# A change to a kernel

A Trainium2 kernel in raw Bass. Each change is traced through the code before it is run; then its result is given, and at the end why.

## The inputs

From the reference program:

~~~python
kernel_name = 'mk_early_fusion_d2_tok_img768_r4_f1f5f2'
~~~

The reference program's inputs, by name, type and shape:

~~~text
x: float32 [16, 3, 96, 96]
txt: float32 [16, 512, 192]
L0_tok_ln_w: float32 [3, 96, 96]
L0_tok_ln_b: float32 [3, 96, 96]
L0_tok_conv_w: float32 [3, 3, 1, 1]
L0_tok_conv_b: float32 [3]
L0_tok_proj_w: float32 [192, 768]
L0_tok_proj_b: float32 [192]
L0_tok_pos_emb: float32 [1, 36, 192]
L0_attn_W_qkv: float32 [192, 576]
L0_attn_W_proj: float32 [192, 192]
L0_attn_b_proj: float32 [192]
L0_attn_proj_mat: float32 [44, 16]
L0_ffn_Wqk: float32 [192, 384]
L0_ffn_bqk: float32 [384]
L0_ffn_Wv: float32 [3, 192, 64]
L0_ffn_bv: float32 [3, 64]
L0_ffn_conv_w: float32 [64, 1, 3]
L0_ffn_conv_b: float32 [64]
L0_ffn_glob: float32 [4, 64]
L0_ffn_pos_bias: float32 [64, 64]
L0_ffn_Wg1: float32 [192, 32]
L0_ffn_bg1: float32 [32]
L0_ffn_Wg2: float32 [32, 3]
L0_ffn_bg2: float32 [3]
L0_ffn_Wp: float32 [192, 192]
L0_ffn_bp: float32 [192]
L1_attn_wq: float32 [192, 192]
L1_attn_bq: float32 [192]
L1_attn_wk: float32 [192, 192]
L1_attn_bk: float32 [192]
L1_attn_wv: float32 [192, 192]
L1_attn_bv: float32 [192]
L1_attn_wo: float32 [192, 192]
L1_attn_bo: float32 [192]
L1_attn_th1_w: float32 [12, 12]
L1_attn_th1_b: float32 [12]
L1_attn_th2_w: float32 [12, 12]
L1_attn_th2_b: float32 [12]
L1_ffn_Ws: float32 [192, 9]
L1_ffn_bs: float32 [9]
L1_ffn_W1: float32 [9, 192, 768]
L1_ffn_b1: float32 [9, 768]
L1_ffn_W2: float32 [9, 768, 192]
L1_ffn_b2: float32 [9, 192]
~~~

## The kernel

This version passes the check below. Parts that the changes do not touch are left out, as marked.

~~~python
from contextlib import ExitStack
import concourse.bass as bass
from concourse import mybir
from concourse.alu_op_type import AluOpType as ALU
ACT = mybir.ActivationFunctionType
AX = mybir.AxisListType
F32, I32, U32 = mybir.dt.float32, mybir.dt.int32, mybir.dt.uint32
B = 16
IMG, PATCH, CH = 96, 16, 3
SIDE = IMG // PATCH
NPATCH = SIDE * SIDE
PIX = CH * PATCH * PATCH
NTXT = 512
N = NPATCH + NTXT
R = 110
T = 5
NP = R * T
LAST = N - R * (T - 1)
D = 192
C = 96
KC = D // C
H = 12
# ... lines 23 to 28 left out
E1 = 9
FF = 768
FC = FF // 128
SL = 128
SLOT_TILES = (B * N + E1 * (SL - 1)) // SL
# ... lines 34 to 43 left out
SB = 3
PC = 64
NC = D // PC
HG = H // 4
# ... lines 48 to 54 left out
class Signal:
    def __init__(self, nc, name, per, primed=False):
        self.sem, self.per, self.first = nc.alloc_semaphore(name), per, int(primed)
    def prime(self, eng):
        eng.sem_inc(self.sem, self.per)
    def now(self, turn, k):
        return turn * self.per + (self.first * self.per + k)
    def before(self, turn, k):
        assert self.first and k >= 1
        return turn * self.per + k
class Count:
    def __init__(self, nc, name, first=0):
        self.sem, self.first = nc.alloc_semaphore(name), first
    def prime(self, eng):
        eng.sem_inc(self.sem, self.first)
# ... lines 70 to 80 left out
def stand(k, eng):
    eng.sem_inc(k.passed, 1)
# ... lines 83 to 86 left out
def row(v):
    return v.rearrange("(a n) -> a n", a=1)
def setup(k, A):
    nc = k.nc
    k.X = nc.alloc_sbuf_tensor("X", [R, B * T, D], F32)
# ... lines 92 to 95 left out
    k.PS = nc.alloc_psum_tensor("PS", [128, 8, 512], F32)
# ... lines 97 to 123 left out
def patch_tokens(k, A):
    nc, X, PS = k.nc, k.X, k.PS
    KP = PIX // 128
    with ExitStack() as ctx:
        def sb(name, shape):
            return ctx.enter_context(nc.sbuf_tensor(name, shape, F32))
# ... lines 130 to 147 left out
        w_in = nc.alloc_semaphore("tk_w_in")
# ... lines 149 to 152 left out
        NW = 16 * 7
        with nc.Block() as block:
            @block.sync
            def _(sp):
                sp.dma_start(projT[:], A["tok_proj_wT"].rearrange("(q p) n -> p q n", p=128)).then_inc(w_in, 16)
                sp.dma_start(cw[:], row(A["L0_tok_conv_w"].rearrange("o c y x -> (o c y x)"))
                             .broadcast_to([128, CH * CH])).then_inc(w_in, 16)
                sp.dma_start(cb[:], row(A["L0_tok_conv_b"]).broadcast_to([128, CH])).then_inc(w_in, 16)
                sp.dma_start(pb[:], row(A["L0_tok_proj_b"]).broadcast_to([NPATCH, D])).then_inc(w_in, 16)
# ... lines 162 to 164 left out
                sp.wait_ge(w_in, NW)
# ... lines 166 to 180 left out
            def _(dve):
                dve.memset(cbw[:], 0.0).then_inc(copied, 1)
                dve.wait_ge(w_in, NW)
# ... lines 184 to 188 left out
                for c in range(CH):
                    w = weff[:, 2 * c:2 * c + 2, :]
                    for o in range(CH):
                        s = cw[:, o * CH + c:o * CH + c + 1]
                        p = projT[:, 2 * o:2 * o + 2, :]
                        if o == 0:
                            dve.tensor_scalar(w, p, s, None, ALU.mult).then_inc(copied, 1)
                        else:
                            dve.scalar_tensor_tensor(w, p, s, w, ALU.mult, ALU.add).then_inc(copied, 1)
# ... lines 198 to 212 left out
        added = Signal(nc, "tk_added", 1, primed=True)
        with nc.Block() as block:
            @block.vector
            def _(dve):
                added.prime(dve)
                with dve.Fori(0, B) as b:
# ... lines 219 to 242 left out
                    dve.sem_inc(added.sem, 1)
# ... lines 244 to 250 left out
            def _(pe):
                with pe.Fori(0, B) as b:
# ... lines 253 to 262 left out
                    pe.wait_ge(added.sem, added.before(b, 1))
# ... lines 264 to 267 left out
class Norm:
# ... lines 269 to 271 left out
        def sb(n, shape):
            return ctx.enter_context(nc.sbuf_tensor(name + n, shape, F32))
# ... lines 274 to 285 left out
    def dve(self, dve, b):
# ... lines 287 to 299 left out
        dve.wait_ge(self.turned.sem, self.turned.before(b, 3))
        for t in range(T):
            dve.tensor_scalar(self.xn[:, t, :], k.X[:, b * T + t, :], self.mv[:, t, 0:1], self.rstd[:, t:t + 1],
                              ALU.subtract, ALU.mult).then_inc(self.xn_ready.sem, 1)
# ... lines 304 to 307 left out
        PS, ident = self.k.PS, self.k.ident
# ... lines 309 to 316 left out
        PS, W = self.k.PS, (T - 1) * R
# ... lines 318 to 325 left out
def performer(k, A):
    nc, X, PS, ident = k.nc, k.X, k.PS, k.ident
    outer = ExitStack()
    def keep(name, shape):
        return outer.enter_context(nc.sbuf_tensor(name, shape, F32))
# ... lines 331 to 336 left out
    with ExitStack() as ctx:
        feat = ctx.enter_context(nc.sbuf_tensor("pf_feat", [C, HM], F32))
        wT = ctx.enter_context(nc.sbuf_tensor("pf_wT", [C, 2, KC, D], F32))
        w_in, z, tr, cp, ml = (nc.alloc_semaphore("pf_" + n) for n in ("w_in", "z", "tr", "cp", "ml"))
        HC = H // KC
        NW = 16 * (3 + HC)
        with nc.Block() as block:
            @block.sync
            def _(sp):
                sp.dma_start(wqkv[:], chunked(A["L0_attn_W_qkv"])).then_inc(w_in, 16)
                sp.dma_start(wp[0:C], chunked(A["L0_attn_W_proj"])).then_inc(w_in, 16)
                sp.dma_start(wp[C:C + 1, KC - 1, :], row(A["L0_attn_b_proj"])).then_inc(w_in, 16)
# ... lines 349 to 351 left out
                sp.wait_ge(w_in, NW)
# ... lines 353 to 365 left out
            def _(pe):
                pe.wait_ge(w_in, NW)
# ... lines 368 to 382 left out
    with ExitStack() as ctx:
# ... lines 384 to 387 left out
        with nc.Block() as block:
# ... lines 389 to 403 left out
            def _(act):
                with act.Fori(0, B) as b:
                    act.wait_ge(reduced.sem, reduced.before(b, T))
                    nm.act(act, b)
            @block.tensor
            def _(pe):
                nm.turned.prime(pe)
                with pe.Fori(0, B) as b:
                    pe.wait_ge(reduced.sem, reduced.before(b, T))
                    nm.pe(pe, b)
                    pe.wait_ge(nm.xT_ready.sem, nm.xT_ready.now(b, 3))
                    for t in range(T):
                        p = 3 + 2 * (t % 2)
                        pe.wait_ge(reduced.sem, reduced.now(b, t - 1) if t >= 2 else reduced.before(b, T - 1 + t))
# ... lines 418 to 422 left out
    with nc.Block() as block:
        r, g = nc.alloc_semaphore("pf_r"), nc.alloc_semaphore("pf_g")
        @block.vector
        def _(dve):
            dve.tensor_reduce(mx[:, 0:1], kmax[:], AX.X, ALU.max).then_inc(r, 1)
            dve.wait_ge(g, 1)
            dve.tensor_scalar(nstab[:], mx[:, 1:2], -1.0, None, ALU.mult).then_inc(r, 1)
        @block.gpsimd
        def _(pool):
            pool.wait_ge(r, 1)
            pool.partition_all_reduce(mx[:, 1:2], mx[:, 0:1], 128, bass.bass_isa.ReduceOp.max).then_inc(g, 1)
    RATIO, EPS, HC = M ** -0.5, 1e-4, H // KC
    with ExitStack() as ctx:
        def sb(name, shape):
            return ctx.enter_context(nc.sbuf_tensor("pf_" + name, shape, F32))
# ... lines 438 to 451 left out
        ready = nc.alloc_semaphore("pf_ready")
# ... lines 453 to 474 left out
        yprod = Signal(nc, "pf_y", T)
        added = Signal(nc, "pf_added", T, primed=True)
        def by_head(a):
            return a.rearrange("p c (h m) -> p c h m", m=M)
        with nc.Block() as block:
            @block.gpsimd
            def _(pool):
# ... lines 482 to 491 left out
                with pool.Fori(0, B) as b:
                    nm.pool(pool, b)
                    for t in range(T):
# ... lines 495 to 499 left out
                        pool.tensor_scalar(f[:, p], e[:, p], EPS, RATIO, ALU.add, ALU.mult).then_inc(kf.sem, 1)
                    for t in range(T):
# ... lines 502 to 508 left out
                        pool.tensor_scalar(f[:, p], e[:, p], EPS, RATIO, ALU.add, ALU.mult).then_inc(qf.sem, 1)
            @block.vector
            def _(dve):
# ... lines 512 to 514 left out
                with dve.Fori(0, B) as b:
                    nm.dve(dve, b)
                    step = Chain(dve, dvk, b)
                    for t in range(T):
# ... lines 519 to 523 left out
                        dve.tensor_tensor(by_head(e[:, p]), by_head(PS[0:R, 3 * p:3 * p + 2, 0:HM]),
                                          diag[:, p, :].rearrange("p (c h) -> p c h", c=KC).unsqueeze(3)
                                          .broadcast_to([R, KC, HC, M]), ALU.subtract).then_inc(kexp_in.sem, 1)
# ... lines 527 to 540 left out
                    for t in range(T):
# ... lines 542 to 551 left out
                        dve.tensor_tensor(by_head(e[:, p]), by_head(PS[0:R, 0:2, 0:HM]),
                                          diag[:, p, :].rearrange("p (c h) -> p c h", c=KC).unsqueeze(3)
                                          .broadcast_to([R, KC, HC, M]), ALU.subtract).then_inc(qexp_in.sem, 1)
# ... lines 555 to 557 left out
                        dve.tensor_tensor(o[:].rearrange("p (h d) -> p h d", d=HD), on[:, :, 0:HD],
                                          z[:].unsqueeze(2).broadcast_to([R, H, HD]), ALU.mult).then_inc(o_ready.sem, 1)
                        dve.wait_ge(yprod.sem, yprod.now(b, t + 1))
                        dve.tensor_tensor(X[:, b * T + t, :], PS[0:R, 7, 0:D], X[:, b * T + t, :], ALU.add) \
                           .then_inc(added.sem, 1)
                    step.end()
            @block.scalar
            def _(act):
                HALF = 0.125 ** 0.5
                with act.Fori(0, B) as b:
                    act.wait_ge(added.sem, added.before(b, T))
# ... lines 569 to 597 left out
            def _(pe):
# ... lines 599 to 601 left out
                with pe.Fori(0, B) as b:
                    pe.wait_ge(added.sem, added.before(b, T))
# ... lines 604 to 634 left out
                    for t in range(T):
# ... lines 636 to 664 left out
                        ins.then_inc(yprod.sem, 1)
    outer.close()
def gated_attention(k, A):
    nc, X, PS, ident = k.nc, k.X, k.PS, k.ident
# ... lines 669 to 671 left out
    with ExitStack() as ctx:
        def sb(name, shape):
            return ctx.enter_context(nc.sbuf_tensor("ga_" + name, shape, F32))
# ... lines 675 to 681 left out
        w_in = nc.alloc_semaphore("ga_w_in")
        NW = 16 * (4 * 2 + 2 * E0 + 2 + 2 + 2 + 2)
        GROUPS = [(0, 128, 0), (D, 128, 128), (128, 64, 256), (D + 128, 64, 320)]
        def load(sp):
            for src, n, dst in GROUPS:
                sp.dma_start(wqk[0:C, :, dst:dst + n], chunked(A["L0_ffn_Wqk"])[:, :, src:src + n]).then_inc(w_in, 16)
                sp.dma_start(wqk[C:C + 1, KC - 1, dst:dst + n], row(A["L0_ffn_bqk"])[:, src:src + n]).then_inc(w_in, 16)
            for e in range(E0):
                sp.dma_start(wv[0:C, :, e * HD0:(e + 1) * HD0], chunked(A["L0_ffn_Wv"][e])).then_inc(w_in, 16)
                sp.dma_start(wv[C:C + 1, KC - 1, e * HD0:(e + 1) * HD0], row(A["L0_ffn_bv"][e])).then_inc(w_in, 16)
            sp.dma_start(wg1[0:C], chunked(A["L0_ffn_Wg1"])).then_inc(w_in, 16)
            sp.dma_start(wg1[C:C + 1, KC - 1, :], row(A["L0_ffn_bg1"])).then_inc(w_in, 16)
            sp.dma_start(wg2[0:HID], A["L0_ffn_Wg2"]).then_inc(w_in, 16)
            sp.dma_start(wg2[HID:HID + 1], row(A["L0_ffn_bg2"])).then_inc(w_in, 16)
            sp.dma_start(wp[0:C], chunked(A["L0_ffn_Wp"])).then_inc(w_in, 16)
            sp.dma_start(wp[C:C + 1, KC - 1, :], row(A["L0_ffn_bp"])).then_inc(w_in, 16)
            sp.dma_start(cw[:], A["L0_ffn_conv_w"].rearrange("d a w -> d (a w)")).then_inc(w_in, 16)
            sp.dma_start(cb[:], A["L0_ffn_conv_b"].rearrange("(d a) -> d a", a=1)).then_inc(w_in, 16)
            sp.wait_ge(w_in, NW)
# ... lines 701 to 722 left out
        ready = nc.alloc_semaphore("ga_ready")
# ... lines 724 to 746 left out
        yprod = Signal(nc, "ga_y", T)
        added = Signal(nc, "ga_added", T, primed=True)
# ... lines 749 to 755 left out
        with nc.Block() as block:
# ... lines 757 to 772 left out
            def _(dve):
                added.prime(dve)
                dve.wait_ge(ready, 5)
                dve.wait_ge(w_in, NW)
                with dve.Fori(0, B) as b:
# ... lines 778 to 787 left out
                    dve.scalar_tensor_tensor(qc[:, 0:N], q01[0:HD0, 2:N + 2], cw[:, 2:3], qc[:, 0:N],
                                             ALU.mult, ALU.add).then_inc(conv.sem, 1)
# ... lines 790 to 822 left out
                    for i in range(NU + 5):
                        if i < NU:
                            dve.wait_ge(score.sem, score.now(b, i + 1))
                            step(dve.tensor_reduce(nmx[:, i:i + 1], scores(i), AX.X, ALU.max, negate=True))
                            dve.tensor_scalar(nmx[:, i:i + 1], nmx[:, i:i + 1], SCALE, None, ALU.mult).then_inc(bias.sem, 1)
# ... lines 828 to 834 left out
                        if 0 <= u < NU:
# ... lines 836 to 838 left out
                            dve.tensor_scalar(comb[:, u // E0 % 2, e * HD0:(e + 1) * HD0], PS[0:R, 6, 0:HD0],
                                              rw[:, u:u + 1], None, ALU.mult).then_inc(combined.sem, 1)
                        if last_of_tile(i - 4):
                            t = (i - 4) // E0
                            dve.wait_ge(yprod.sem, yprod.now(b, t + 1))
                            dve.tensor_tensor(X[:, b * T + t, :], PS[0:R, 7, 256:256 + D], X[:, b * T + t, :], ALU.add) \
                               .then_inc(added.sem, 1)
                    step.end()
            @block.scalar
            def _(act):
                with act.Fori(0, B) as b:
                    act.wait_ge(added.sem, added.before(b, T))
# ... lines 851 to 886 left out
            def _(pe):
                nm.turned.prime(pe)
                pe.wait_ge(ready, 5)
                pe.wait_ge(w_in, NW)
                xT = nm.xT
                with pe.Fori(0, B) as b:
                    pe.wait_ge(added.sem, added.before(b, T))
# ... lines 894 to 921 left out
                    for i in range(NU + 5):
# ... lines 923 to 958 left out
                        if last_of_tile(i - 3):
                            t = (i - 3) // E0
                            pe.wait_ge(combined.sem, combined.now(b, i - 2))
                            if t >= 1:
                                pe.wait_ge(added.sem, added.now(b, t))
# ... lines 964 to 966 left out
                        if last_of_tile(i - 4):
# ... lines 968 to 972 left out
                            ins.then_inc(yprod.sem, 1)
def talking_heads(k, A):
    nc, X, PS, ident = k.nc, k.X, k.PS, k.ident
    HALF, HK = NP // 2, N // 2
    outer = ExitStack()
    def keep(name, shape):
        return outer.enter_context(nc.sbuf_tensor("th_" + name, shape, F32))
# ... lines 980 to 985 left out
    b2 = keep("b2", [128, HG])
    one = keep("one", [128, HG])
    ones = keep("ones", [R, 1])
    mix = keep("mix", [MR, H, QH])
    with ExitStack() as ctx:
# ... lines 991 to 993 left out
        w_in, z, cp, wz = (nc.alloc_semaphore("th_" + n) for n in ("w_in", "z", "cp", "wz"))
        NW = 16 * (4 * NC + 4 + 8 * H + 1)
        with nc.Block() as block:
            @block.sync
            def _(sp):
                for c in range(NC):
                    for a in range(2):
                        sp.dma_start(wq[0:C, :, c, a, :], chunked(A["attn1_wqT"])[:, :, c * PC:(c + 1) * PC]).then_inc(w_in, 16)
                        sp.dma_start(wq[C:C + 1, KC - 1, c, a, :], row(A["L1_attn_bq"])[:, c * PC:(c + 1) * PC]).then_inc(w_in, 16)
                for w, n in ((wk, "k"), (wv, "v")):
                    sp.dma_start(w[0:C], chunked(A[f"attn1_w{n}T"])).then_inc(w_in, 16)
                    sp.dma_start(w[C:C + 1, KC - 1, :], row(A["L1_attn_b" + n])).then_inc(w_in, 16)
# ... lines 1006 to 1011 left out
                for h in range(H):
                    for s in range(2):
                        p = s * 64 + h * QH
                        sp.dma_start(th2[p:p + QH, :], A["attn1_th2_wT"][h:h + 1].broadcast_to([QH, H])).then_inc(w_in, 16)
                        sp.dma_start(b1[p:p + QH, :], row(A["L1_attn_th1_b"])[:, h:h + 1].broadcast_to([QH, 1])).then_inc(w_in, 16)
                    sp.dma_start(b2[h % 4 * 32:h % 4 * 32 + HD, h // 4:h // 4 + 1],
                                 row(A["L1_attn_th2_b"])[:, h:h + 1].broadcast_to([HD, 1])).then_inc(w_in, 16)
                    sp.dma_start(wo[h % 4 * 32:h % 4 * 32 + HD, h // 4, :], A["attn1_woT"][h * HD:(h + 1) * HD, :]).then_inc(w_in, 16)
                sp.dma_start(wo[HD:HD + 1, 0, :], row(A["L1_attn_bo"])).then_inc(w_in, 16)
                sp.wait_ge(w_in, NW)
            @block.gpsimd
            def _(pool):
# ... lines 1024 to 1026 left out
                pool.memset(b2[:], 0.0).then_inc(wz, 1)
# ... lines 1028 to 1039 left out
            def _(dve):
                dve.wait_ge(w_in, NW)
                dve.wait_ge(z, 5)
                dve.tensor_reduce(d2[:], d3[:].rearrange("p h n -> p n h"), AX.X, ALU.add).then_inc(cp, 1)
                dve.tensor_scalar(th1[:], th1[:], HD ** -0.5, None, ALU.mult).then_inc(cp, 1)
                dve.wait_ge(cp, 2)
                dve.tensor_tensor(mix[:], th2[:].unsqueeze(2).broadcast_to([MR, H, QH]),
                                  d2[:].unsqueeze(1).broadcast_to([MR, H, QH]), ALU.mult).then_inc(cp, 1)
    with ExitStack() as ctx:
        def sb(name, shape):
            return ctx.enter_context(nc.sbuf_tensor("th_" + name, shape, F32))
# ... lines 1051 to 1063 left out
        ready = nc.alloc_semaphore("th_ready")
# ... lines 1065 to 1077 left out
        mixed = Count(nc, "th_mixed", SB)
# ... lines 1079 to 1083 left out
        yprod = Signal(nc, "th_y", T)
        added = Signal(nc, "th_added", T, primed=True)
        with nc.Block() as block:
# ... lines 1087 to 1120 left out
            def scale_mix(dve, b, g, i):
                n, p = b * NTILE + g * QG, i % SB
                dve.wait_ge(prob.sem, prob.at(n, i + 1))
                dve.wait_ge(mixed.sem, mixed.at(n, i + 1 - SB))
                dve.reciprocal(rs[:, p:p + 1], rs[:, p:p + 1]).then_inc(dvu.sem, 1)
                dve.wait_ge(dvu.sem, dvu.at(n, i + 1))
                dve.tensor_scalar(mixn[:, p], mix[:], rs[:, p:p + 1], None, ALU.mult).then_inc(scaled.sem, 1)
            def keep_values(dve, b, g, nq):
# ... lines 1129 to 1132 left out
                stand(k, dve)
                dve.tensor_tensor(oT[:, 2, bass.ds(g * GQ, nq)], PS[:, MB + 1, VO:VO + nq],
                                  shift[:, 2:3].broadcast_to([128, nq]), ALU.add).then_inc(summed.sem, 1)
            @block.vector
            def _(dve):
                added.prime(dve)
                dve.wait_ge(ready, 4)
                with dve.Fori(0, B) as b:
# ... lines 1141 to 1148 left out
                    dve.tensor_tensor(shift[:], PS[:, VPB + 2, 0:HG], b2[:], ALU.mult).then_inc(shifted.sem, 1)
# ... lines 1150 to 1165 left out
                    for t in range(T):
                        dve.wait_ge(yprod.sem, yprod.now(b, t + 1))
                        dve.tensor_tensor(X[:, b * T + t, :], PS[0:R, t, 0:D], X[:, b * T + t, :], ALU.add) \
                           .then_inc(added.sem, 1)
            def exponentials(act, b, g, i):
                n, p = b * NTILE + g * QG, i % SB
                act.wait_ge(bias.sem, bias.at(n, i + 1))
                act.wait_ge(mixed.sem, mixed.at(n, i + 1 - SB))
                act.activation(P[:, p, 0:N].rearrange("p (a n) -> p a n", a=2), PS[0:MR, 2 * p:2 * p + 2, 0:HK], ACT.Exp,
                               bias=nb[:, p:p + 1], accum_out=rs[:, p:p + 1]).then_inc(prob.sem, 1)
            def keep_mixed(act, b, g, i, nq):
                n = b * NTILE + g * QG
                act.wait_ge(mixed.sem, mixed.at(n, i + 1))
# ... lines 1179 to 1181 left out
            def _(act):
                prob.prime(act)
                p2copy.prime(act)
                with act.Fori(0, B) as b:
                    act.wait_ge(added.sem, added.before(b, T))
# ... lines 1187 to 1213 left out
            def mixing(pe, b, g, i):
# ... lines 1215 to 1224 left out
                ins.then_inc(mixed.sem, 1)
# ... lines 1226 to 1236 left out
            def _(pe):
                nm.turned.prime(pe)
                score.prime(pe)
                mixed.prime(pe)
                summed.prime(pe)
                pe.wait_ge(ready, 4)
                xT = nm.xT
                with pe.Fori(0, B) as b:
                    pe.wait_ge(added.sem, added.before(b, T))
# ... lines 1246 to 1269 left out
                    for hg in range(HG):
                        for t in range(T):
                            ins = pe.matmul(PS[:, VPB + 2, hg:hg + 1], v[0:rows(t), t, 4 * hg:4 * hg + 4, :], ones[0:rows(t), :],
# ... lines 1273 to 1287 left out
                    for t in range(T):
                        for c in range(HG):
                            ins = pe.matmul(PS[0:R, t, 0:D], oT[:, c, t * R:(t + 1) * R], wo[:, c, :], start=c == 0, stop=c == HG - 1)
                        ins.then_inc(yprod.sem, 1)
    outer.close()
def experts(k, A):
    nc, X, PS = k.nc, k.X, k.PS
    HALF = NP // 2
    NT = B * T
    tokens = nc.dram_tensor("ex_tokens", (NT * R, D), F32, kind="Internal").ap()
    listed = nc.dram_tensor("ex_listed", (SLOT_TILES * SL, 1), F32, kind="Internal").ap()
    outputs = nc.dram_tensor("ex_outputs", (SLOT_TILES * SL, D), F32, kind="Internal").ap()
    with ExitStack() as outer:
        def keep(name, shape, dt=F32):
            return outer.enter_context(nc.sbuf_tensor("ex_" + name, shape, dt))
        prob = keep("prob", [R, NT])
        rest = keep("rest", [R, NT])
# ... lines 1305 to 1319 stand in the diff
    with ExitStack() as ctx:
        def sb(name, shape):
            return ctx.enter_context(nc.sbuf_tensor("ex_" + name, shape, F32))
        ws = sb("ws", [C + 1, KC, E1])
        rank = sb("rank", [R, E1])
        true = sb("true", [R, T, E1])
        nm = Norm(k, ctx, "ex_")
        e = sb("e", [R, T, E1])
        mx = sb("mx", [R, T])
        sm = sb("sm", [R, T])
        pm = sb("pm", [R, T])
        w_in, ready = nc.alloc_semaphore("ex_w_in"), nc.alloc_semaphore("ex_ready")
        dv = Signal(nc, "ex_dv", 10)
        saved = Signal(nc, "ex_saved", 16, primed=True)
# ... lines 1334 to 1336 left out
        kept = Signal(nc, "ex_kept", 1, primed=True)
        routed = Signal(nc, "ex_routed", 1, primed=True)
        with nc.Block() as block:
            @block.sync
            def _(sp):
                sp.dma_start(ws[0:C], chunked(A["L1_ffn_Ws"])).then_inc(w_in, 16)
                sp.dma_start(ws[C:C + 1, KC - 1, :], row(A["L1_ffn_bs"])).then_inc(w_in, 16)
                sp.wait_ge(w_in, 32)
                saved.prime(sp)
                with sp.Fori(0, B) as b:
                    sp.wait_ge(nm.xn_ready.sem, nm.xn_ready.now(b, T))
                    sp.dma_start(tokens[bass.ds(b * NP, NP), :].rearrange("(t r) d -> r t d", r=R),
# ... lines 1349 to 1351 left out
            def _(pool):
                kept.prime(pool)
                pool.memset(nm.xT[C:C + 1, :, :], 1.0).then_inc(ready, 1)
                pool.wait_ge(ready, 1)
                pool.iota(rank[:], pattern=[[-1, E1]], base=E1, channel_multiplier=0,
# ... lines 1357 to 1360 left out
                pool.affine_select(out=true[:, T - 1, :], in_=true[:, T - 1, :], compare_op=ALU.is_ge, fill=0.0,
                                   base=LAST - 1, pattern=[[0, E1]], channel_multiplier=-1).then_inc(ready, 1)
                with pool.Fori(0, B) as b:
                    nm.pool(pool, b)
                    pool.wait_ge(nm.xT_ready.sem, nm.xT_ready.now(b, 3))
                    stand(k, pool)
                    pool.tensor_copy(xall[:, b], nm.xT[:]).then_inc(kept.sem, 1)
            @block.vector
            def _(dve):
                routed.prime(dve)
                dve.wait_ge(ready, 4)
                with dve.Fori(0, B) as b:
                    dve.wait_ge(saved.sem, saved.before(b, 16))
                    nm.dve(dve, b)
                    step = Chain(dve, dv, b)
                    def wide(a):
                        return a[:].unsqueeze(2).broadcast_to([R, T, E1])
                    dve.wait_ge(logits.sem, logits.now(b, 1))
                    lg = PS[0:R, 3, 0:T * E1].rearrange("p (t e) -> p t e", e=E1)
# ... lines 1380 to 1384 left out
                    step(dve.tensor_tensor(e[:], e[:], wide(sm), ALU.mult))
                    step(dve.tensor_reduce(pm[:], e[:], AX.X, ALU.max))
                    step(dve.tensor_tensor(e[:], e[:], wide(pm), ALU.is_equal))
                    step(dve.tensor_tensor(e[:], e[:], rank[:].unsqueeze(1).broadcast_to([R, T, E1]), ALU.mult))
                    step(dve.tensor_reduce(mx[:], e[:], AX.X, ALU.max))
                    step(dve.tensor_tensor(e[:], e[:], wide(mx), ALU.is_equal))
                    dve.tensor_tensor(chosen[:, bass.ds(b * T, T), :], e[:], true[:], ALU.mult)
                    dve.tensor_copy(prob[:, bass.ds(b * T, T)], pm[:])
                    step(dve.tensor_scalar(rest[:, bass.ds(b * T, T)], pm[:], -1.0, 1.0, ALU.mult, ALU.add))
# ... lines 1394 to 1396 left out
            def _(act):
                with act.Fori(0, B) as b:
                    act.wait_ge(routed.sem, routed.before(b, 1))
                    act.wait_ge(kept.sem, kept.before(b, 1))
# ... lines 1401 to 1404 left out
            def _(pe):
                nm.turned.prime(pe)
                pe.wait_ge(w_in, 32)
                pe.wait_ge(ready, 2)
                with pe.Fori(0, B) as b:
                    pe.wait_ge(routed.sem, routed.before(b, 1))
                    nm.pe(pe, b)
                    pe.wait_ge(nm.xT_ready.sem, nm.xT_ready.now(b, 3))
                    for t in range(T):
                        for c in range(KC):
                            ins = pe.matmul(PS[0:R, 3, t * E1:(t + 1) * E1], nm.xT[0:kin(c), c, t * R:(t + 1) * R],
                                            ws[0:kin(c), c, :], start=c == 0, stop=c == KC - 1)
                    ins.then_inc(logits.sem, 1)
def sort_tokens(k, chosen, slot, expert_of, listed):
    nc, PS = k.nc, k.PS
    NT = B * T
    HT = NT // 2
    JT = -(-B * N // SL)
    with ExitStack() as ctx:
        def sb(name, shape, dt=F32):
            return ctx.enter_context(nc.sbuf_tensor("so_" + name, shape, dt))
        below = sb("below", [R, R])
        every = sb("every", [R, R])
        zero = sb("zero", [SLOT_TILES, SL])
        total = sb("total", [R, NT, E1])
        ahead = [sb("ahead0", [R, NT, E1]), sb("ahead1", [R, NT, E1])]
        fill = sb("fill", [R, JT])
        count = sb("count", [R, E1])
        full = sb("full", [R, E1, JT])
        tiles = sb("tiles", [R, E1])
        end = sb("end", [R, E1 + 1])
        first = sb("first", [R, E1])
        number = sb("number", [R, SLOT_TILES])
        past = sb("past", [R, SLOT_TILES, E1 - 1])
        which = sb("which", [R, SLOT_TILES])
# ... lines 1440 to 1444 left out
        with nc.Block() as block:
            @block.gpsimd
            def _(pool):
# ... lines 1448 to 1454 left out
                pool.iota(fill[:], pattern=[[SL, JT]], base=0, channel_multiplier=0,
# ... lines 1456 to 1460 left out
            def _(sp):
                sp.wait_ge(ones_in, 3)
                sp.dma_start(listed.rearrange("(t p) o -> t (p o)", p=SL), zero[:]).then_inc(zeroed, 16)
                sp.wait_ge(zeroed, 16)
            @block.tensor
            def _(pe):
                pe.wait_ge(made, 1)
                for a in range(2):
                    sel = chosen[:, a * HT:(a + 1) * HT, :].rearrange("p t e -> p (t e)")
                    pe.matmul(PS[0:R, a, 0:HT * E1], below[:], sel, start=True, stop=True)
                    pe.matmul(PS[0:R, 2 + a, 0:HT * E1], every[:], sel, start=True, stop=True).then_inc(counted, 1)
            @block.vector
            def _(dve):
# ... lines 1474 to 1481 left out
                rank = PS[0:R, 0:2, 0:HT * E1].rearrange("p a (t e) -> p a t e", e=E1)
                tot = PS[0:R, 2:4, 0:HT * E1].rearrange("p a (t e) -> p a t e", e=E1)
# ... lines 1484 to 1494 left out
                step(dve.tensor_tensor(full[:], count[:].unsqueeze(2).broadcast_to([R, E1, JT]),
                                       fill[:].unsqueeze(1).broadcast_to([R, E1, JT]), ALU.is_gt))
                step(dve.tensor_reduce(tiles[:], full[:], AX.X, ALU.add))
                step(dve.memset(end[:, 0:1], 0.0))
                for e in range(E1):
                    step(dve.tensor_tensor(end[:, e + 1:e + 2], end[:, e:e + 1], tiles[:, e:e + 1], ALU.add))
                step(dve.tensor_scalar(first[:], end[:, 0:E1], float(SL), None, ALU.mult))
                step(dve.tensor_tensor(a[:], a[:], first[:].unsqueeze(1).broadcast_to([R, NT, E1]), ALU.add))
                step(dve.tensor_tensor(a[:].rearrange("p (a t) e -> p a t e", a=2), rank,
                                       a[:].rearrange("p (a t) e -> p a t e", a=2), ALU.add))
                step(dve.tensor_tensor(a[:], a[:], chosen[:], ALU.mult))
                step(dve.tensor_reduce(at[:], a[:], AX.X, ALU.add))
                step(dve.tensor_copy(slot[:], at[:]))
                step(dve.tensor_tensor(past[:], number[:].unsqueeze(2).broadcast_to([R, SLOT_TILES, E1 - 1]),
# ... lines 1509 to 1515 stand in the diff
    with ExitStack() as ctx:
        def sb(name, shape, dt=F32):
# ... lines 1518 to 1524 stand in the diff
        where = sb("where", [R, T], U32)
        lists = sb("lists", [SLOT_TILES, SL])
        w_in = nc.alloc_semaphore("ea_w_in")
        hprod = Signal(nc, "ea_hprod", FC)
        gelu = Signal(nc, "ea_gelu", FC, primed=True)
        yprod = Signal(nc, "ea_yprod", T, primed=True)
        added = Signal(nc, "ea_added", T, primed=True)
        picked = Signal(nc, "ea_picked", 1)
        written = Signal(nc, "ea_written", 16 * T)
        ready = nc.alloc_semaphore("ea_ready")
        listed_in = nc.alloc_semaphore("ea_listed_in")
        turned = nc.alloc_semaphore("ea_turned")
        with nc.Block() as block:
            @block.sync
            def _(sp):
# ... lines 1540 to 1553 stand in the diff
                    pool.wait_ge(picked.sem, picked.now(b, 1))
                    stand(k, pool)
                    for t in range(T):
                        pool.indirect_dma_start(listed, bass.IndirectOffsetOnAxis(ap=where[0:rows(t), t:t + 1], axis=0),
                                                mine[0:rows(t), t:t + 1], None).then_inc(written.sem, 16)
                    pool.wait_ge(written.sem, written.now(b, 16 * T))
                    stand(k, pool)
                pool.dma_start(lists[:], listed.rearrange("(t p) o -> t (p o)", p=SL)).then_inc(listed_in, 16)
# ... lines 1562 to 1574 stand in the diff
            def _(act):
                gelu.prime(act)
                with act.Fori(0, B) as b:
                    for f in range(FC):
                        act.wait_ge(hprod.sem, hprod.now(b, f + 1))
                        if f == 0:
                            act.wait_ge(yprod.sem, yprod.before(b, T))
                        bank = 2 * (f % 2)
                        act.activation(h[:, f, :].rearrange("p (a n) -> p a n", a=2), PS[:, bank:bank + 2, 0:HALF],
                                       ACT.Gelu).then_inc(gelu.sem, 1)
# ... lines 1585 to 1591 stand in the diff
                        bank = 2 * (f % 2)
                        pe.wait_ge(gelu.sem, gelu.now(b, f - 1) if f >= 2 else gelu.before(b, FC - 1 + f))
                        stand(k, pe)
                        for c in range(KC):
                            for a in range(2):
                                ins = pe.matmul(PS[:, bank + a, 0:HALF], w1[0:kin(c), c, f * 128:(f + 1) * 128],
                                                xall[0:kin(c), b, c, a * HALF:(a + 1) * HALF], start=c == 0, stop=c == KC - 1)
                        ins.then_inc(hprod.sem, 1)
                    for t in range(T):
                        if t % 4 == 0:
                            pe.wait_ge(added.sem, added.now(b, 1) if t else added.before(b, T))
# ... lines 1603 to 1614 stand in the diff
        def sb(name, shape, dt=F32):
# ... lines 1616 to 1622 stand in the diff
        h = sb("h", [SL, FF])
        hT = sb("hT", [128, FC, SL])
        y = sb("y", [SL, D])
        w_in, ready = nc.alloc_semaphore("ce_w_in"), nc.alloc_semaphore("ce_ready")
        picked = Signal(nc, "ce_picked", 1)
        gathered = Signal(nc, "ce_gathered", 16)
        xturned = Signal(nc, "ce_xturned", 1, primed=True)
        xcopied = Signal(nc, "ce_xcopied", 1, primed=True)
        hprod = Signal(nc, "ce_hprod", 1, primed=True)
        gelu = Signal(nc, "ce_gelu", 1)
        hturned = Signal(nc, "ce_hturned", 1, primed=True)
        hcopied = Signal(nc, "ce_hcopied", 1)
        yprod = Signal(nc, "ce_yprod", 1, primed=True)
        ycopied = Signal(nc, "ce_ycopied", 1, primed=True)
        stored = Signal(nc, "ce_stored", 16, primed=True)
        NW = 16 * (2 * E1 + 2)
        with nc.Block() as block:
            @block.sync
            def _(sp):
                for e in range(E1):
# ... lines 1643 to 1649 stand in the diff
                    sp.dma_start(outputs[bass.ds(i * SL, SL), :], y[:]).then_inc(stored.sem, 16)
                sp.wait_ge(stored.sem, stored.now(SLOT_TILES - 1, 16))
            @block.gpsimd
            def _(pool):
                pool.memset(xT[C:C + 1, :, :], 1.0).then_inc(ready, 1)
                pool.wait_ge(ready, 1)
                with pool.Fori(0, SLOT_TILES) as i:
                    pool.tensor_copy(here[:], token_of[:, bass.ds(i, 1)]).then_inc(picked.sem, 1)
                    pool.wait_ge(picked.sem, picked.now(i, 1))
                    pool.wait_ge(xturned.sem, xturned.before(i, 1))
                    stand(k, pool)
                    pool.indirect_dma_start(x[:], None, tokens, bass.IndirectOffsetOnAxis(ap=here[:], axis=0)) \
                        .then_inc(gathered.sem, 16)
                    pool.wait_ge(gathered.sem, gathered.now(i, 16))
                    stand(k, pool)
            def turn_tokens(pe, i):
                pe.wait_ge(gathered.sem, gathered.now(i, 16))
                pe.wait_ge(xcopied.sem, xcopied.before(i, 1))
                for c in range(KC):
                    ins = pe.transpose(PS[0:C, 0, c * SL:(c + 1) * SL], x[:, c * C:(c + 1) * C], ident[:])
                ins.then_inc(xturned.sem, 1)
            def first_product(pe, i):
                e = pe.value_load(expert_of[0:1, bass.ds(i, 1)], min_val=0, max_val=E1 - 1)
                pe.wait_ge(xcopied.sem, xcopied.now(i, 1))
                stand(k, pe)
# ... lines 1675 to 1678 left out
                ins.then_inc(hprod.sem, 1)
            def turn_gelu(pe, i):
                pe.wait_ge(gelu.sem, gelu.now(i, 1))
                for f in range(FC):
                    ins = pe.transpose(PS[:, 4 + f // 3, f % 3 * SL:(f % 3 + 1) * SL], h[:, f * 128:(f + 1) * 128], ident[:])
                ins.then_inc(hturned.sem, 1)
            def second_product(pe, i):
                e = pe.value_load(expert_of[0:1, bass.ds(i, 1)], min_val=0, max_val=E1 - 1)
                pe.wait_ge(hcopied.sem, hcopied.now(i, 1))
# ... lines 1688 to 1695 stand in the diff
                    s.prime(pe)
                pe.wait_ge(w_in, NW)
                pe.wait_ge(ready, 1)
                turn_tokens(pe, 0)
                first_product(pe, 0)
                with pe.Fori(0, SLOT_TILES - 1) as j:
                    turn_tokens(pe, j + 1)
                    turn_gelu(pe, j)
# ... lines 1704 to 1708 left out
            def _(act):
                xcopied.prime(act)
                with act.Fori(0, SLOT_TILES) as i:
                    act.wait_ge(xturned.sem, xturned.now(i, 1))
                    act.wait_ge(hprod.sem, hprod.before(i, 1))
                    act.activation(xT[0:C, :, :], PS[0:C, 0, 0:KC * SL].rearrange("p (c n) -> p c n", c=KC), ACT.Copy) \
                       .then_inc(xcopied.sem, 1)
                    act.wait_ge(hprod.sem, hprod.now(i, 1))
                    act.wait_ge(hturned.sem, hturned.before(i, 1))
                    act.activation(h[:].rearrange("p (a n) -> p a n", a=2), PS[:, 2:4, 0:HF], ACT.Gelu).then_inc(gelu.sem, 1)
# ... lines 1719 to 1732 stand in the diff
        y = [ctx.enter_context(nc.sbuf_tensor(f"ad_y{t}", [R, D], F32)) for t in range(T)]
        where = ctx.enter_context(nc.sbuf_tensor("ad_where", [R, T], U32))
        picked = Signal(nc, "ad_picked", 1)
        gathered = [Signal(nc, f"ad_gathered{t}", 16) for t in range(T)]
        added = Signal(nc, "ad_added", T, primed=True)
        with nc.Block() as block:
            @block.gpsimd
            def _(pool):
                with pool.Fori(0, B) as b:
                    pool.wait_ge(added.sem, added.before(b, T))
                    stand(k, pool)
                    pool.tensor_copy(where[:], slot[:, bass.ds(b * T, T)]).then_inc(picked.sem, 1)
                    pool.wait_ge(picked.sem, picked.now(b, 1))
                    stand(k, pool)
                    for t in range(T):
                        pool.indirect_dma_start(y[t][:], None, outputs, bass.IndirectOffsetOnAxis(ap=where[:, t:t + 1], axis=0)) \
                            .then_inc(gathered[t].sem, 16)
            @block.vector
            def _(dve):
                added.prime(dve)
                with dve.Fori(0, B) as b:
                    for t in range(T):
                        dve.wait_ge(gathered[t].sem, gathered[t].now(b, 16))
                        stand(k, dve)
                        xt = X[:, b * T + t, :]
                        dve.scalar_tensor_tensor(xt, y[t][:], prob[:, bass.ds(b * T + t, 1)], xt, ALU.mult, ALU.add) \
                           .then_inc(added.sem, 1)
# ... lines 1760 to 1774 left out
def build(nc, A, out, stages=99):
# ... lines 1776 to 1788 left out
_AS_IS = ["txt", "L0_tok_conv_w", "L0_tok_conv_b", "L0_tok_proj_b", "L0_tok_pos_emb", "L0_attn_W_qkv",
# ... lines 1790 to 1792 left out
          "L1_ffn_bs", "L1_ffn_W1", "L1_ffn_b1", "L1_ffn_W2", "L1_ffn_b2"]
# ... lines 1794 to 1823 left out
~~~

## The check

Each version is built for the chip and then run in the instruction-level simulator with its race detector on. The run must end, and the outputs must be finite and agree with the reference within bounds. A version can fail by a data race, a semaphore race, a deadlock, NaN or inf, wrong values, a read of memory that it has not written, or a refusal by the build. The simulator fills memory that was never written with NaN and refuses most reads of bytes that still belong to an earlier tile.

## Change 1, to the kernel above

~~~diff
--- before.py
+++ after.py
@@ -1305,15 +1305,14 @@
         slot = keep("slot", [R, NT], U32)
         expert_of = keep("expert_of", [1, SLOT_TILES], I32)
         token_of = keep("token_of", [SL, SLOT_TILES], U32)
-        ones = keep("ones", [1, SL])
         with ExitStack() as middle:
             xall = middle.enter_context(nc.sbuf_tensor("ex_xall", [C + 1, B, KC, NP], F32))
             with ExitStack() as ctx:
                 chosen = ctx.enter_context(nc.sbuf_tensor("ex_chosen", [R, NT, E1], F32))
                 route(k, A, xall, chosen, prob, rest, tokens)
                 sort_tokens(k, chosen, slot, expert_of, listed)
-            expert_of_all(k, A, xall, rest, slot, token_of, ones, listed)
-        chosen_experts(k, A, token_of, expert_of, ones, tokens, outputs)
+            expert_of_all(k, A, xall, rest, slot, token_of, listed)
+        chosen_experts(k, A, token_of, expert_of, tokens, outputs)
         add_chosen(k, prob, slot, outputs)
 def route(k, A, xall, chosen, prob, rest, tokens):
     nc, PS = k.nc, k.PS
@@ -1509,7 +1508,7 @@
                                        end[:, 1:E1].unsqueeze(1).broadcast_to([R, SLOT_TILES, E1 - 1]), ALU.is_ge))
                 step(dve.tensor_reduce(which[:], past[:], AX.X, ALU.add))
                 step(dve.tensor_copy(expert_of[:], which[0:1, :]))
-def expert_of_all(k, A, xall, rest, slot, token_of, ones, listed):
+def expert_of_all(k, A, xall, rest, slot, token_of, listed):
     nc, X, PS = k.nc, k.X, k.PS
     HALF = NP // 2
     NT = B * T
@@ -1518,7 +1517,8 @@
             return ctx.enter_context(nc.sbuf_tensor("ea_" + name, shape, dt))
         w1 = sb("w1", [C + 1, KC, FF])
         w2 = sb("w2", [128, FC, D])
-        b2 = sb("b2", [1, D])
+        b2 = sb("b2", [R, D])
+        y = sb("y", [R, T, D])
         h = sb("h", [128, FC, NP])
         number = sb("number", [R, NT])
         mine = sb("mine", [R, T])
@@ -1540,14 +1540,12 @@
                 sp.dma_start(w1[0:C], chunked(A["L1_ffn_W1"][0])).then_inc(w_in, 16)
                 sp.dma_start(w1[C:C + 1, KC - 1, :], A["L1_ffn_b1"][0:1, :]).then_inc(w_in, 16)
                 sp.dma_start(w2[:], A["L1_ffn_W2"][0].rearrange("(c p) n -> p c n", c=FC)).then_inc(w_in, 16)
-                sp.dma_start(b2[:], A["L1_ffn_b2"][0:1, :]).then_inc(w_in, 16)
+                sp.dma_start(b2[:], A["L1_ffn_b2"][0:1, :].broadcast_to([R, D])).then_inc(w_in, 16)
             @block.gpsimd
             def _(pool):
-                pool.memset(ones[:], 1.0).then_inc(ready, 1)
-                pool.wait_ge(ready, 1)
                 pool.iota(number[:], pattern=[[R, NT]], base=0, channel_multiplier=1,
                           allow_small_or_imprecise_dtypes=True).then_inc(ready, 1)
-                pool.wait_ge(ready, 2)
+                pool.wait_ge(ready, 1)
                 with pool.Fori(0, B) as b:
                     pool.tensor_copy(mine[:], number[:, bass.ds(b * T, T)])
                     pool.tensor_copy(where[:], slot[:, bass.ds(b * T, T)]).then_inc(picked.sem, 1)
@@ -1562,13 +1560,17 @@
             @block.vector
             def _(dve):
                 added.prime(dve)
+                dve.wait_ge(w_in, 64)
                 with dve.Fori(0, B) as b:
                     for t in range(T):
                         dve.wait_ge(yprod.sem, yprod.now(b, t + 1))
                         stand(k, dve)
+                        dve.tensor_tensor(y[:, t, :], PS[0:R, 4 + t % 4, 0:D], b2[:], ALU.add).then_inc(added.sem, 1)
+                    for t in range(T):
+                        dve.wait_ge(added.sem, added.now(b, t + 1))
+                        stand(k, dve)
                         xt = X[:, b * T + t, :]
-                        dve.scalar_tensor_tensor(xt, PS[0:R, 4 + t % 4, 0:D], rest[:, bass.ds(b * T + t, 1)], xt,
-                                                 ALU.mult, ALU.add).then_inc(added.sem, 1)
+                        dve.scalar_tensor_tensor(xt, y[:, t, :], rest[:, bass.ds(b * T + t, 1)], xt, ALU.mult, ALU.add)
                 dve.wait_ge(turned, 1)
                 dve.tensor_copy(token_of[:], PS[:, 0, 0:SLOT_TILES])
             @block.scalar
@@ -1585,7 +1587,6 @@
             @block.tensor
             def _(pe):
                 yprod.prime(pe)
-                pe.wait_ge(ready, 1)
                 pe.wait_ge(w_in, 64)
                 with pe.Fori(0, B) as b:
                     for f in range(FC):
@@ -1603,12 +1604,13 @@
                         for f in range(FC):
                             if t == 0:
                                 pe.wait_ge(gelu.sem, gelu.now(b, f + 1))
-                            pe.matmul(PS[0:R, 4 + t % 4, 0:D], h[:, f, t * R:(t + 1) * R], w2[:, f, :], start=f == 0, stop=False)
-                        pe.matmul(PS[0:R, 4 + t % 4, 0:D], ones[:, 0:R], b2[:], start=False, stop=True).then_inc(yprod.sem, 1)
+                            ins = pe.matmul(PS[0:R, 4 + t % 4, 0:D], h[:, f, t * R:(t + 1) * R], w2[:, f, :],
+                                            start=f == 0, stop=f == FC - 1)
+                        ins.then_inc(yprod.sem, 1)
                 pe.wait_ge(listed_in, 16)
                 pe.wait_ge(gelu.sem, gelu.now(B - 1, FC))
                 pe.transpose(PS[:, 0, 0:SLOT_TILES], lists[:], k.ident[0:SLOT_TILES, 0:SLOT_TILES]).then_inc(turned, 1)
-def chosen_experts(k, A, token_of, expert_of, ones, tokens, outputs):
+def chosen_experts(k, A, token_of, expert_of, tokens, outputs):
     nc, PS, ident = k.nc, k.PS, k.ident
     HF = FF // 2
     with ExitStack() as ctx:
@@ -1616,7 +1618,7 @@
             return ctx.enter_context(nc.sbuf_tensor("ce_" + name, shape, dt))
         w1 = sb("w1", [C + 1, E1, KC, FF])
         w2 = sb("w2", [128, E1, FC, D])
-        b2 = sb("b2", [1, E1, D])
+        b2 = sb("b2", [SL, E1, D])
         here = sb("here", [SL, 1], U32)
         x = sb("x", [SL, D])
         xT = sb("xT", [C + 1, KC, SL])
@@ -1643,7 +1645,8 @@
                     sp.dma_start(w1[0:C, e], chunked(A["L1_ffn_W1"][e])).then_inc(w_in, 16)
                     sp.dma_start(w2[:, e], A["L1_ffn_W2"][e].rearrange("(c p) n -> p c n", c=FC)).then_inc(w_in, 16)
                 sp.dma_start(w1[C:C + 1, :, KC - 1, :], A["L1_ffn_b1"].rearrange("e (a n) -> a e n", a=1)).then_inc(w_in, 16)
-                sp.dma_start(b2[:], A["L1_ffn_b2"].rearrange("e (a n) -> a e n", a=1)).then_inc(w_in, 16)
+                sp.dma_start(b2[:].rearrange("p e n -> p (e n)"), row(A["L1_ffn_b2"].rearrange("e n -> (e n)"))
+                             .broadcast_to([SL, E1 * D])).then_inc(w_in, 16)
                 stored.prime(sp)
                 with sp.Fori(0, SLOT_TILES) as i:
                     sp.wait_ge(ycopied.sem, ycopied.now(i, 1))
@@ -1688,8 +1691,8 @@
                 pe.wait_ge(ycopied.sem, ycopied.before(i, 1))
                 stand(k, pe)
                 for f in range(FC):
-                    pe.matmul(PS[:, 6, 0:D], hT[:, f, :], w2[:, e, f, :], start=f == 0, stop=False)
-                pe.matmul(PS[:, 6, 0:D], ones[:], b2[:, e, :], start=False, stop=True).then_inc(yprod.sem, 1)
+                    ins = pe.matmul(PS[:, 6, 0:D], hT[:, f, :], w2[:, e, f, :], start=f == 0, stop=f == FC - 1)
+                ins.then_inc(yprod.sem, 1)
             @block.tensor
             def _(pe):
                 for s in (xturned, hprod, hturned, yprod):
@@ -1719,14 +1722,17 @@
             @block.vector
             def _(dve):
                 ycopied.prime(dve)
+                dve.wait_ge(w_in, NW)
                 with dve.Fori(0, SLOT_TILES) as i:
+                    e = dve.value_load(expert_of[0:1, bass.ds(i, 1)], min_val=0, max_val=E1 - 1)
                     dve.wait_ge(hturned.sem, hturned.now(i, 1))
                     dve.wait_ge(yprod.sem, yprod.before(i, 1))
                     dve.tensor_copy(hT[:].rearrange("p (a f) n -> p a (f n)", a=2), PS[:, 4:6, 0:FC // 2 * SL]) \
                        .then_inc(hcopied.sem, 1)
                     dve.wait_ge(yprod.sem, yprod.now(i, 1))
                     dve.wait_ge(stored.sem, stored.before(i, 16))
-                    dve.tensor_copy(y[:], PS[:, 6, 0:D]).then_inc(ycopied.sem, 1)
+                    stand(k, dve)
+                    dve.tensor_tensor(y[:], PS[:, 6, 0:D], b2[:, e, :], ALU.add).then_inc(ycopied.sem, 1)
 def add_chosen(k, prob, slot, outputs):
     nc, X = k.nc, k.X
     with ExitStack() as ctx:
~~~

### Trace

1. Hunks in diff order.
   - `experts`: `ones` ([1, SL]) goes; both callees lose that argument.
   - `expert_of_all`: signature; `b2` becomes [R, D]; new `y` [R, T, D].
   - SP there: `b2` load becomes a broadcast of one row to 110 partitions, still +16 on `w_in`.
   - Pool there: memset of `ones` and one `ready` wait go; the remaining wait is `ready` >= 1.
   - DVE there: wait `w_in` 64; `tensor_tensor` from banks 4 + t % 4 plus `b2` into `y` now carries `added`; a second loop waits `added.now(b, t + 1)` and writes `X`.
   - PE there: `ready` wait gone; bias matmul gone; `stop` at f == FC - 1; `yprod` on the last matmul.
   - `chosen_experts`: `b2` becomes [SL, E1, D], broadcast load; bias matmul into bank 6 gone; DVE waits `w_in` NW, loads `e`, and adds `b2[:, e, :]` while evacuating bank 6.

2. Names. Does any use of the dropped `ones` survive? The removed lines were its memset, its two matmuls and its passing. The other printed `ones` is made by `keep("ones", [R, 1])` inside `talking_heads`, a local. Calls and signatures agree: `expert_of_all(k, A, xall, rest, slot, token_of, listed)` on both sides, and `chosen_experts(k, A, token_of, expert_of, tokens, outputs)`. The printed lines hold no dangling name.

3. `ready` in `expert_of_all`. Increments are now one, from the iota of `number`; Pool waits for 1, then copies from `number`. PE's removed wait protected only `ones`; its remaining operands are `w1`, `w2`, `xall`, `h`, `lists` and the identity, covered by `w_in` 64, the gelu waits, `listed_in` and earlier blocks. The iota itself had followed only the `ones` memset, which it does not read.

4. Who writes `b2` before DVE reads it? SP issues four loads (two for `w1`, one each for `w2`, `b2`), 4 × 16 = 64, and DVE has `dve.wait_ge(w_in, 64)`. The full count means all four have landed. The source `A["L1_ffn_b2"][0:1, :].broadcast_to([R, D])` has the same form as `A["attn1_th2_wT"][h:h + 1].broadcast_to([QH, H])`, and the destination names each element once.

5. Matmul group. For t = 0, f runs 0..5: `start` at 0, `stop` at 5. `ins` is the f = 5 matmul. TensorE matmuls complete in program order, so `yprod` on it covers the earlier five. Contribution of the bias moves to DVE: (product + b2) × rest + X, the same formula as before.

6. Count of `added`: per T = 5, primed 5. At b = 0, TT t raises it to 6, 7, 8, 9, 10; the second loop waits `now(0, t + 1)` = 6..10. At b = 7 the waits are 41..45; at b = 15, 81..85. Only DVE increments it, once per t. Could a wait be met early by another increment? Each awaited value needs the t-th TT to have counted, so `y[:, t, :]` is written when its STT starts.

7. Cycle check. PE at t = 4 waits `added.now(b, 1)`; DVE's TT t = 0 needs only `yprod.now(b, 1)`. DVE reaches TT t = 4 after four earlier TTs, none waiting on t = 4's product. The second loop waits on DVE's own prior instructions, already issued. PE at t = 0 of b + 1 waits `before(b + 1, 5)` = 5(b + 1) + 5, the value after TT t = 4 of b. Nothing stands still.

8. PSUM banks. t = 4 reuses bank 4; its matmul waits `added.now(b, 1)`, now posted by the TT that read bank 4. At b + 1, banks 4 to 7 are written after all five TTs of b. The STT no longer reads PSUM, so losing its increment frees no bank too early.

9. `y` across iterations: does TT t = 0 of b + 1 overwrite `y[:, 0, :]` while STT t = 0 of b still reads it? The `added` increments come from TTs, so no semaphore covers the STTs. Both are on DVE. The Trainium skill describes ScalarE, VectorE and GpSimd queues as strict FIFO, and its VectorE page has the next op not start until the pipe empties; its warning concerns read-after-write, where data is not yet visible, while here a read precedes a write. For t = 0, four other STTs also lie between. The printed code leans on the engine's order harder: in `patch_tokens`, `dve.scalar_tensor_tensor(w, p, s, w, ...)` follows the write of `w` with no wait printed between. A write-after-read behind a FIFO engine is therefore closed. The true read-after-write has its wait (step 6).

10. `X` without an increment. Each (b, t) slice is touched once; the next printed reader is `add_chosen`, in a later block. No engine in this block waited on `added` for `X`. The unsignalled `tensor_copy(token_of...)` at the same queue's tail is read by Pool in the next block, so the block end already has to complete DVE; that also covers release of `y`.

11. Operand rules. TT has one PSUM input and one SBUF, fp32. STT has `y` and `X` in SBUF, both from partition 0, with a [R, 1] scalar at partition 0: no quadrant mismatch. `y` and `X` do not overlap.

12. Space. `y` adds 3840 bytes per partition. X takes 61440 and xall 70400; with `w1` 6144, `w2` 4608, `h` 13200, `b2` 768 and small ones, the named part stays near 163 KB, far below about 208 KiB. In `chosen_experts` `b2` was 9 × 192 × 4 = 6912 bytes on its one partition and is 6912 now; fewer partitions reserved the same bytes, so there is no growth.

13. `chosen_experts` load: 2 × 9 + 2 = 20 DMAs, NW = 320; DVE waits NW. The destination `p (e n)` is contiguous, and the source row is 1728 wide in e-then-n order, so `b2[:, e, :]` is expert e's bias on all 128 partitions.

14. `dve.value_load`: `expert_of` was written in `sort_tokens`, an earlier block; PE loads the same word with the same bounds. i runs 0..76 (9911 // 128 = 77 tiles), matching the tile PE multiplies. Is DVE's evacuation aligned? `yprod.now(i, 1)` = i + 2, after prime 1 and i + 1 products; then `stored.before(i, 16)` guards `y`. `ycopied` on the add lets PE rewrite bank 6 via `ycopied.before`. One PSUM input again; the dynamic offset is along the free axis.

15. DVE's prime precedes its `w_in` wait, and SP issues all weight loads before waiting on `ycopied`, so no cycle arises.

16. Weighing: no fault found. The riskiest new access is the rewrite of `y[:, t, :]` in the next trip, closed by DVE's FIFO order; the fresh read of `y` is closed by `dve.wait_ge(added.sem, added.now(b, t + 1))`. Residual doubt lies in the register load on DVE and the detector's view of that rewrite. The forecast is a pass.

Verdict before the run: it passes the check (chance of passing: 87 in 100).

### Result

The version failed with a data race.

~~~text
RaceCondition: Single-core race (core 0)
WRITE(ea_y) without proper synchronization with prior op READ(ea_y) which is DVE instruction #8269, but this WRITE is only synchronized with DVE instructions through #8268.
Prior Instruction I-4686 : DVE TensorScalarPtr out=[dt.float32@X_set:R[DVE_tmp_4684][[15360, 110], [1, 192]]] in=[dt.float32@ea_y_set:[[960, 110], [1, 192]], dt.float32@ex_rest_set:R[DVE_tmp_4689][[80, 110], [1, 1]], dt.float32@X_set:R[DVE_tmp_4684][[15360, 110], [1, 192]]] op0=AluOpType.mult reverse0=False op1=AluOpType.add reverse1=False apply_transpose=False is_tensor_scalar_addr=False is_scalar_tensor_tensor=True is_tensor_tensor_scan=False negate_second_output=False 
Current Instruction I-4657 : DVE TensorTensor out=[dt.float32@ea_y_set:[[960, 110], [1, 192]]] in=[dt.float32@PS_set+2048:[[4096, 110], [1, 192]], dt.float32@ea_b2_set:[[192, 110], [1, 192]]] op=AluOpType.add  update:S[ea_added]++1
~~~

## Trying a fix

The message names a rewrite of `ea_y`: current I-4657 is the `tensor_tensor` writing `y[:, 0, :]` (offset 0, `ea_added` ++1), prior I-4686 the `scalar_tensor_tensor` reading it. That read is DVE #8269; the write is synchronized only through #8268, likely the t = 4 add. Change 1's `scalar_tensor_tensor` line lost its increment. A trip's own waits, `added.now(b, 1)` to `added.now(b, T)`, count only the adds, and the next trip's add waits only for `yprod`, so nothing covers the read; queue order is not accepted as completion. A repair needs an increment on each read and a wait ahead of the next trip's writes. Widening `added` to 2 * T supplies both with no new semaphore, and PE's waits keep meaning the adds. No other printed buffer shows this slip.

~~~diff
--- before.py
+++ after.py
@@ -1529,5 +1529,5 @@
         gelu = Signal(nc, "ea_gelu", FC, primed=True)
         yprod = Signal(nc, "ea_yprod", T, primed=True)
-        added = Signal(nc, "ea_added", T, primed=True)
+        added = Signal(nc, "ea_added", 2 * T, primed=True)
         picked = Signal(nc, "ea_picked", 1)
         written = Signal(nc, "ea_written", 16 * T)
@@ -1563,4 +1563,5 @@
                 dve.wait_ge(w_in, 64)
                 with dve.Fori(0, B) as b:
+                    dve.wait_ge(added.sem, added.before(b, 2 * T))
                     for t in range(T):
                         dve.wait_ge(yprod.sem, yprod.now(b, t + 1))
@@ -1571,5 +1572,6 @@
                         stand(k, dve)
                         xt = X[:, b * T + t, :]
-                        dve.scalar_tensor_tensor(xt, y[:, t, :], rest[:, bass.ds(b * T + t, 1)], xt, ALU.mult, ALU.add)
+                        dve.scalar_tensor_tensor(xt, y[:, t, :], rest[:, bass.ds(b * T + t, 1)], xt, ALU.mult, ALU.add) \
+                           .then_inc(added.sem, 1)
                 dve.wait_ge(turned, 1)
                 dve.tensor_copy(token_of[:], PS[:, 0, 0:SLOT_TILES])
~~~

The prime gives 10; trip b's adds reach 10b + 15 and its reads 10b + 20, exactly what trip b + 1 awaits before writing `y`. PE's `added.before(b, T)` is 10b + 5, the previous trip's fifth add, so banks 4 to 7 stay guarded without a cycle. The new risk is a semaphore race from both kinds of increment on one semaphore, but all come from DVE in order. A fault hidden in `chosen_experts`, such as DVE's register load, remains possible. Chance of passing: 88 in 100.

The patched version passed the check.

The run confirms that the message's pair is ordered and that no second fault which the check can see stood behind it; the patched version was not run on a chip. The patch cures the fault and keeps the bias add on DVE. Waiting for all five reads at the top of a trip is slightly wider than needed: `added.before(b, T + t + 1)` ahead of each add would wait only for that slice's read. That form was not tried. The try also says that a repair needs an increment on each read, which asks for too much. The message counts DVE's instructions "through" a number, so a count posted by the last read, awaited at the top of the next trip, should cover the earlier reads as well. The printed Pool code relies on the same thing: `pool.tensor_copy(mine[:], ...)` has no increment and is covered by `picked` on the copy after it. This form was not tried either.

## Why change 1 failed

The rule comes from the message: the race detector does not take DVE's queue order as completion, so before the bytes of a read are rewritten on the same queue there must be a wait on a count that the read, or a later compute instruction of its queue, posts, or an explicit drain. Before the change there was no `y`: the `scalar_tensor_tensor` read PSUM directly and carried the increment that PE awaited.

On a chip the objection is likely the checker's alone (not run). The Trainium skill's TensorE page calls DVE strict FIFO. The VectorE page's measured same-engine staleness is read-after-write, while this is write-after-read with four STTs between.

The trace in hindsight. Step 9 found the right pair and even said "no semaphore covers the STTs", then closed it with "A write-after-read behind a FIFO engine is therefore closed". It assumed that the race detector credits issue order. Step 6's own values showed `added` ending each trip with the fifth add.

Two supports were weak. The VectorE page, after saying that the next op waits for the pipe to empty, adds that a next op which is not held starts earlier; step 9 dropped that warning. Its `patch_tokens` precedent has left-out lines directly after the `scalar_tensor_tensor`, and the order there may rest on a wait among them, so nothing follows from it.

Step 16 named this rewrite as the riskiest access but let the same FIFO argument close it. The counts in steps 6, 7, 12, 13 and 14 hold on recount.

To carry over. When a change adds a buffer that one engine both reads and rewrites across loop trips, find, before the rewrite, a wait that covers the read, on a count posted by the read or by a later compute instruction of its queue, or an explicit drain; same-queue order on DVE did not satisfy this race detector.
